# A change to a kernel

A Trainium2 kernel in raw Bass. Each change is traced through the code before it is run; then its result is given, and at the end why.

## The inputs

From the reference program:

~~~python
kernel_name = 'mk_gnn_resnorm_d2_gnn_r8_8e4340'
~~~

The reference program's inputs, by name, type and shape:

~~~text
x: float32 [6250, 256]
src: int32 [106250]
dst: int32 [106250]
edge_attr_256: float32 [106250, 256]
L0_gnn_W1: float32 [256, 256]
L0_gnn_b1: float32 [256]
L0_gnn_W2: float32 [256, 256]
L0_gnn_b2: float32 [256]
L0_gnn_bn1_gamma: float32 [256]
L0_gnn_bn1_beta: float32 [256]
L0_gnn_bn1_mean: float32 [256]
L0_gnn_bn1_var: float32 [256]
L0_gnn_bn2_gamma: float32 [256]
L0_gnn_bn2_beta: float32 [256]
L0_gnn_bn2_mean: float32 [256]
L0_gnn_bn2_var: float32 [256]
L1_gnn_W1m: float32 [256, 256]
L1_gnn_b1m: float32 [256]
L1_gnn_W2m: float32 [256, 256]
L1_gnn_b2m: float32 [256]
L1_gnn_W1u: float32 [256, 512]
L1_gnn_b1u: float32 [512]
L1_gnn_W2u: float32 [512, 256]
L1_gnn_b2u: float32 [256]
L1_gnn_gamma: float32 [256]
L1_gnn_beta: float32 [256]
~~~

## The kernel

This version passes the check below. Parts that the changes do not touch are left out, as marked.

~~~python
from collections import namedtuple
from contextlib import ExitStack
import numpy as np
import concourse.bass as bass
from concourse import mybir
ALU = mybir.AluOpType
ACT = mybir.ActivationFunctionType
AX_X = mybir.AxisListType.X
F32 = mybir.dt.float32
F32R = mybir.dt.float32r
I32 = mybir.dt.int32
P = 128
D = 256
KD = D // P
TILES = 8
PAIRS = TILES // 2
GROUP = TILES * P
# ... lines 18 to 20 left out
ROUND = 16
PER_ROUND = ROUND // PAIRS
ERING = 8
AHEAD = 3
ZBANKS = 4
# ... lines 26 to 32 left out
STAGES_A = dict(xt=-10, xc=0, h=0, hx=1, z1=1, d0=1, d1=2, d2=3, g=3, z2=4, u=7, uT=8, y0=8, y1=9, st=10, dev0=11, dev1=12,
                x1=13, yr=14, xa=15, xb=16, y=16, xab=18)
STAGES_B = dict(xa=0, xb=8, over=-1, q=0, v0=3, g0=4, v1=7, g=8, w0=11, w1=12, r=13, dev0=16, dev1=17, t=20, s=21, ss=24,
                o=33, out=35)
DEV_A, DEV_B = 17, 17
ENDING = 80
NO = -10 ** 6
LAST_A = dict(
    xc=(None, None, -10, -8, -5), h=(None, None, -10, -1, 0), hx=(None, None, -9, -1, 1), z1=(None, None, -9, -1, 1),
    d0=(None, None, 15, NO, NO), d1=(None, None, 15, NO, NO), d2=(None, None, 15, NO, NO),
# ... lines 43 to 49 stand in the diff
    v0=(None, -16, -7, 9, 16), g0=(None, -16, -8, 4, 7), v1=(None, -13, -5, 13, 19), g=(None, -15, -6, 5, 15),
    w0=(None, -12, -2, 17, 20), w1=(None, -11, -1, NO, NO), r=(None, -11, 1, 11, 16), dev0=(None, NO, NO, NO, NO),
    dev1=(None, NO, NO, NO, NO), t=(-16, -3, 4, 12, 18), s=(-14, 2, 6, 14, 20), ss=(-12, 3, 11, 17, 20),
    nb=(1, 9, 15, NO, NO), o=(1, 11, 16, NO, NO), rows=(NO, NO, NO, 20, 20), out=(2, 15, 16, 17, 18))
LAST_SUMS = 7
COPIES = (None, -16, -14, -11, -6, -3, 3)
TURNS = (-16, -14, -12, -8, -3, 0, 10)
ADDITIONS = (-16, -14, -12, -10, -5, -2, 2)
EARLY = 2
# ... lines 59 to 61 left out
Tiles_a = namedtuple("Tiles_a", "xt h xc g u x1 y xa xb")
Tiles_b = namedtuple("Tiles_b", "q g2 r s o xa xb some")
# ... lines 64 to 73 left out
def groups(eng, body, first, stop):
    for i in range(first):
        for q in range(PER_ROUND):
            body(i, q)
    with eng.Fori(0, stop - first) as r:
        for q in range(PER_ROUND):
            body(r + first, q)
def known(n):
    return isinstance(n, int)
def build(nc, x, xT, src, dst, edge, edgeT, w1T, w2T, w1m, w2mT, w1u, w2u, vt, vr, out):
# ... lines 84 to 86 left out
    G = -(-E // GROUP)
    M = G * PAIRS
# ... lines 89 to 91 left out
    R = N // CHUNK
    ROUNDS = R + 1
# ... lines 94 to 98 left out
    assert P <= repeated < 2 * P and M == ROUND * ROUNDS and G > full and KH == 2 * KD and G <= P and CHUNK % 2 == 0 and N % 4 == 2
# ... lines 100 to 102 left out
    LOOP_A, LOOP_B = (3, ROUNDS - 1), (4, ROUNDS - 1)
    A_END, B_END = M + max(LAST_A["degrees"]), M + max(n for places in LAST_B.values() for n in places if n is not None)
    LAST = C - 5
    def due(stage, at, stages, last, i, s):
        places = last.get(stage, (None,) * 5)
        found = []
        if stage in stages:
            q, r = divmod(at + stages[stage], ROUND)
# ... lines 111 to 117 left out
    def last_group(places, i, s):
        found = [G - LAST_SUMS + e for e, n in enumerate(places) if known(i) and n is not None and M + n == i * ROUND + s]
        return divmod(found[0], PER_ROUND) if found else None
# ... lines 121 to 144 left out
    with ExitStack() as ctx:
        def sb(name, shape, dt=F32):
            return ctx.enter_context(nc.sbuf_tensor(name, shape, dt))
        def sem(name):
            return ctx.enter_context(nc.semaphore(name))
        def sems(name, n):
            return [sem(f"{name}{i}") for i in range(n)]
        bank = [ctx.enter_context(nc.psum_tensor(f"bank{i}", [P, 512], F32)) for i in range(8)]
# ... lines 153 to 158 left out
        m_sb = [m_all[:, s, :, 0:D] for s in range(ROUND)]
        with ExitStack() as first:
            def sb_first(name, shape):
                return first.enter_context(nc.sbuf_tensor(name, shape, F32))
# ... lines 163 to 165 left out
        m_hi, m_lo = ([sb(f"{n}{j}", [P, 2 * D], F32R) for j in range(ZBANKS)] for n in ("m_hi", "m_lo"))
        src_p, src_u = sb("src_p", [P, TILES, G], I32), sb("src_u", [P, TILES, G], I32)
        rel_p, rel_u = sb("rel_p", [P, TILES, G]), sb("rel_u", [P, TILES, G])
        src_0 = sb("src_0", [P, 2, TILES], I32)
        sel = [sb(f"sel{s}", [P, TILES, P], F32R) for s in range(2)]
# ... lines 171 to 179 left out
        rel_k = sb("rel_k", [P, TILES])
# ... lines 181 to 222 left out
        def tiles_a(c):
# ... lines 224 to 228 left out
            x1, xa, xb = (m_all[:, i, e:e + 1, 0:D] for i in (12, 13, 14))
            return Tiles_a(xt_x[:, :, n0:n0 + chunks[c][1]], h, xc, g, u, x1, message_rows(e, 4, 1), xa, xb)
# ... lines 231 to 258 left out
        win_in, vt_in, w1m_in, consts_in = map(sem, ("win_in", "vt_in", "w1m_in", "consts_in"))
        src_first, ends_in = sem("src_first"), sems("ends_in", 2)
        consts_made = sem("consts_made")
        tiny = sem("tiny")
        win_ready, win_spread, extent_ready, counted, general_made = map(
            sem, ("win_ready", "win_spread", "extent_ready", "counted", "general_made"))
        ends_ready, lists_turned, lists_made = map(sem, ("ends_ready", "lists_turned", "lists_made"))
        bn_made, acc_zero, w_fused, w_kept = map(sem, ("bn_made", "acc_zero", "w_fused", "w_kept"))
        e_in, m_in = sems("e_in", ERING), sems("m_in", ROUND)
        ez_in, z_out = sems("ez_in", 2), sems("z_out", 2)
        early_in, early_made, early_kept, early_out, early_summed = (
# ... lines 270 to 275 stand in the diff
        waited, iota_put, last_ahead = sem("waited"), sem("iota_put"), sem("last_ahead")
        gen_go, gen_added, gen_rel, gen_sel, gen_seg, gen_copied, gen_turned, gen_acc = map(
            sem, ("gen_go", "gen_added", "gen_rel", "gen_sel", "gen_seg", "gen_copied", "gen_turned", "gen_acc"))
        (xt_in, a_h, a_xc, a_hx, a_z1, a_g, a_z2, a_u, a_uT, a_rs, a_x1, a_xab, a_y, a_yr, a_clear,
         a_dev, xab_out, y_out) = map(sem, (
            "xt_in", "a_h", "a_xc", "a_hx", "a_z1", "a_g", "a_z2", "a_u", "a_uT", "a_rs", "a_x1",
            "a_xab", "a_y", "a_yr", "a_clear", "a_dev", "xab_out", "y_out"))
        (xa_in, xb_in, b_over, b_q, b_v0, b_v, b_g0, b_g, b_w, b_r, b_s, b_nb, b_o, b_dev, o_out) = map(sem, (
            "xa_in", "xb_in", "b_over", "b_q", "b_v0", "b_v", "b_g0", "b_g", "b_w", "b_r", "b_s", "b_nb", "b_o", "b_dev", "o_out"))
        xt_x_in, w2u_in, bias_in = sem("xt_x_in"), sem("w2u_in"), sem("bias_in")
        xa_x_in, xb_x_in, x_dev = sems("xa_x_in", 3), sems("xb_x_in", 3), sems("x_dev", 2)
        last_dev = sems("last_dev", 2)
        eps_added, rooted, x_x1, x_o = map(sem, ("eps_added", "rooted", "x_x1", "x_o"))
# ... lines 289 to 299 left out
        def edge_rows(n):
            g, j = divmod(n, PAIRS)
            rows = edge[first_edge(g):first_edge(g) + GROUP, :].rearrange("(p u) d -> p u d", u=TILES)
# ... lines 303 to 312 left out
        ends_by_psum = PER_ROUND * (ROUNDS - 1)
        def by_sbuf(i, q):
            return PER_ROUND * i + q < 1 or ends_by_psum <= PER_ROUND * i + q < G
        def z_bank(s):
            return bank[4 + s % ZBANKS]
        def e_bank(s):
            return bank[4 + s % 2]
        ahead_bank = bank[6:8]
        def node_bank(c, i):
            if known(c) and c == R + 1 and not i:
                return bank[(G - 2) % 2]
            return bank[(4 + 2 * (c - R) if ending(c) else 2) + i]
        def v_bank(c, half):
            return bank[4 + 2 * (c - R) + half if ending(c) else 3]
        def w_bank(c):
            return v_bank(c, 0)
        def e_used(i, s):
            return 16 * (2 * i + s // ERING + 1)
# ... lines 331 to 336 stand in the diff
            return 32 * i + 32 + 32 * (M // ROUND)
        def whole_message(i, s):
            return known(i) and ROUND * i + s >= M - PAIRS
        def early(i, s):
            return known(i) and ROUND * i + s >= M - EARLY * PAIRS
        def early_tiles(k):
            g, j = G - EARLY + k // 3, k % 3
            first = 2 * j + tile_of(*divmod(PAIRS * g + j, ROUND))
            return g, first, 2 * j + (1 if j == 2 else 2)
# ... lines 346 to 349 left out
        def tile_of(i, s):
            return 1 if known(i) and ROUND * i + s == M - PAIRS else 0
# ... lines 352 to 354 left out
        def _(sp):
            sp.dma_start(src_0[:], src[0:2 * GROUP].rearrange("(g p u) -> p g u", p=P, u=TILES)).then_inc(src_first, 16)
            sp.dma_start(vt_sb[:], vt).then_inc(vt_in, 16)
            for n in range(ERING):
# ... lines 359 to 361 left out
                if n in (1, 5):
                    g = n // PAIRS
                    sp.dma_start(ez_sb[g][:], edge_columns(g, TILES - AHEAD, TILES)).then_inc(ez_in[g], 16)
# ... lines 365 to 369 left out
            def load_again(n, early=False):
                g, j = divmod(n, PAIRS)
# ... lines 372 to 378 left out
                elif j < 3:
                    sp.dma_start(eT_sb[slot], edge_columns(g, 2 * j, 2 * j + (2 if j < 2 else 1))).then_inc(e_in[slot], 16)
                if j == 2:
                    sp.wait_ge(z_out[g % 2], 16 * (g // 2 + 1))
# ... lines 383 to 385 left out
            def store_ahead(g):
                sp.wait_ge(z_kept0, g + 1)
                sp.wait_ge(z_kept, g + 1)
                sp.dma_start(z_dram[g], zc_sb[g % 2][:]).then_inc(z_out[g % 2], 16)
            def edges_first(n):
                g, j = divmod(n, PAIRS)
# ... lines 392 to 397 left out
                if j == 0 and 1 <= g < G - 1:
                    sp.wait_ge(pair_summed, PAIRS * g)
                    sp.dma_start(ez_sb[(g + 1) % 2][:], edge_columns(g + 1, TILES - AHEAD, TILES)
# ... lines 401 to 403 left out
            def edges_second(n, early=False):
                g, j = divmod(n, PAIRS)
# ... lines 406 to 411 left out
            def node_a(i, s):
# ... lines 413 to 421 left out
                for c in due_a("xab", i, s):
                    rows, t = rows_of(c)[0], tiles_a(c)
                    sp.wait_ge(a_xab, 2 * (c + 1))
                    sp.dma_start(node_rows(xa_dram, c), t.xa[0:rows, :, :]).then_inc(xab_out, 16)
                    sp.dma_start(node_rows(xb_dram, c), t.xb[0:rows, :, :]).then_inc(xab_out, 16)
# ... lines 427 to 429 left out
            def node_b(i, s):
                for c in due_b("xa", i, s):
                    rows, t = rows_of(c)[0], tiles_b(c)
                    if ending(c):
                        sp.wait_ge(added, 2 * M - PAIRS)
                    elif c and not apart_b(c):
                        sp.wait_ge(b_r, c)
                    elif not c:
# ... lines 438 to 440 left out
                    sp.dma_start(t.xa[0:rows, :, :], node_rows(xa_dram, c)).then_inc(loaded, 16)
                for c in due_b("xb", i, s):
# ... lines 443 to 445 left out
                    if ending(c):
                        sp.wait_ge(added, 2 * M - PAIRS)
                    loaded = xb_x_in[c - R + 1] if apart_b(c) else xb_in
                    sp.dma_start(t.xb[0:rows, :, :], node_rows(xb_dram, c)).then_inc(loaded, 16)
# ... lines 450 to 478 left out
            with sp.If(is_general > 0):
# ... lines 480 to 482 left out
                for n in range(A_END + 1):
                    node_a(*divmod(n, ROUND))
# ... lines 485 to 488 left out
                for n in range(B_END + 1):
                    node_b(*divmod(n, ROUND))
            with sp.Else():
                for n in range(A_END + 1):
# ... lines 493 to 495 left out
                    node_a(*divmod(n, ROUND))
# ... lines 497 to 499 left out
                for n in range(B_END + 1):
                    edges_second(n, True)
                    early_columns(n)
                    node_b(*divmod(n, ROUND))
            sp.wait_ge(o_out, 16 * C)
        @block.gpsimd
        def _(pool):
            def gather(table, sources, n, first=0):
                g, j = divmod(n, PAIRS)
                for t in range(first, 2):
                    u = 2 * j + t
# ... lines 511 to 517 stand in the diff
            pool.memset(eps[:], EPS).then_inc(consts_made, 1)
            pool.memset(root[:], -0.5).then_inc(consts_made, 1)
            pool.wait_ge(consts_made, 5)
            pool.affine_select(out=ident[:], in_=ident[:], compare_op=ALU.not_equal, fill=1.0, base=0,
                               pattern=[[-1, P]], channel_multiplier=1).then_inc(consts_made, 1)
            pool.wait_ge(src_first, 16)
            for n in range(2 * PAIRS):
                gather(x, lambda g, u: src_0[:, g, u:u + 1], n)
            pool.wait_ge(lists_made, 2)
            for n in range(2 * PAIRS, M):
                if n >= ROUND:
                    pool.wait_ge(pair_summed, n - ROUND + 1)
                gather(x, lambda g, u: src_p[:, u, g:g + 1], n)
            def deviation(m, rows, at, n):
                pool.tensor_tensor(m.ve[0:rows, at], m.mv[0:rows, at, 1], eps[0:rows, at], ALU.add).then_inc(eps_added, 1)
# ... lines 533 to 543 left out
            pool.wait_ge(pair_summed, M)
            pool.wait_ge(y_out, 16 * C)
            for n in range(M):
# ... lines 547 to 549 left out
                if n >= ROUND:
                    pool.wait_ge(added, M + n - ROUND + 1)
                gather(y_dram, lambda g, u: src_u[:, u, g:g + 1], n, tile_of(*divmod(n, ROUND)))
            for k, (c, second) in enumerate(roots):
# ... lines 554 to 560 left out
                elif c == R - 2:
# ... lines 562 to 566 left out
        def _(act):
# ... lines 568 to 583 left out
            def keep_weights():
                act.wait_ge(w_fused, 1)
                for k in range(KD):
                    act.copy(wmu_sb[:, k, :], bank[2 + k][:]).then_inc(w_kept, 1)
            def keep_bias():
                act.wait_ge(w_fused, 2)
                act.copy(bmu[0:1, :], bank[2][0:1, :]).then_inc(w_kept, 1)
            def node_a(i, s):
                for c in due_a("xc", i, s):
                    w, t = span(c)[1], tiles_a(c)
                    if ending(c):
                        act.wait_ge(xt_x_in, 16)
                        act.wait_ge(pair_summed, M - ROUND + (2 if c == R else 2 * PAIRS))
# ... lines 597 to 603 left out
                for c in due_a("g", i, s):
# ... lines 605 to 608 left out
                    for k in range(KD):
                        last = act.activation(t.g[:, k, 0:w], node_bank(c, 0)[:, k * CHUNK:k * CHUNK + w], ACT.Gelu,
                                              bias=b1_f[:, k:k + 1])
                    last.then_inc(a_g, 1)
                for c in due_a("x1", i, s):
# ... lines 614 to 617 left out
                    for b in range(blocks):
                        x1 = node_bank(c, 1)[0:rows, b * D:(b + 1) * D]
                        last = act.activation(x1, x1, ACT.Identity, bias=m.nb[0:rows, b:b + 1], scale=m.rs[0:rows, b:b + 1])
                    last.then_inc(a_x1, 1)
            def node_b(i, s):
# ... lines 623 to 629 left out
                for half, (stage, made, done) in enumerate((("g0", b_v0, b_g0), ("g", b_v, b_g))):
                    for c in due_b(stage, i, s):
# ... lines 632 to 635 left out
                        for k in range(KD):
                            last = act.activation(t.g2[:, half, k, 0:w], v_bank(c, half)[:, k * CHUNK:k * CHUNK + w],
                                                  ACT.Gelu, bias=vec(("b1u_lo", "b1u_hi")[half], k))
                        last.then_inc(done, 1)
# ... lines 640 to 643 left out
                        act.wait_ge(o_out, 16 * c)
                    for b in range(blocks):
                        act_scale = m.rs[0:rows, blocks + b:blocks + b + 1]
                        last = act.activation(t.o[0:rows, b, :], t.s[0:rows, b, :], ACT.Identity,
                                              bias=m.nb[0:rows, b:b + 1], scale=act_scale)
                    last.then_inc(b_o, 1)
            def move_edges(i, s):
                act.wait_ge(e_in[s % ERING], e_used(i, s))
                if not (known(i) and ROUND * i + s < 2):
# ... lines 653 to 658 stand in the diff
                g = PER_ROUND * i + q
                if known(g) and g == G - 1:
                    act.wait_ge(last_ahead, 1)
                else:
                    act.wait_ge(pair_summed, PAIRS * g + 2)
                if not (known(i) and PER_ROUND * i + q < 2):
                    act.wait_ge(z_out[q % 2], 32 * i + 16 * (q // 2))
                act.copy(zc_sb[q % 2][:, 0:2 * D], ahead_bank[0][:]).then_inc(z_kept0, 1)
            def keep_third(i, q):
                g = PER_ROUND * i + q
                act.wait_ge(pair_summed, PAIRS * g + (2 if known(g) and g == G - 1 else PAIRS))
                act.copy(zc_sb[q % 2][:, 2 * D:3 * D], ahead_bank[1][:, 0:D]).then_inc(z_kept, 1)
            def keep_early(k):
                act.wait_ge(early_made, k + 1)
                if k:
                    act.wait_ge(early_out, 16 * k)
                act.copy(early_z, bank[3][:]).then_inc(early_kept, 1)
            def put_z(i, s, taken):
                act.wait_ge(e_in[s % ERING], e_used_again(i, s))
                if not (known(i) and ROUND * i + s < ZBANKS):
                    act.wait_ge(taken, ROUND * i + s - ZBANKS + 1)
                lo = D if s % PAIRS == 2 and not (taken is act_low and early(i, s)) else tile_of(i, s) * D
                if s % PAIRS == 2 and lo:
# ... lines 682 to 687 stand in the diff
                if s % PAIRS == 3 and not (known(i) and ROUND * i + s < ZBANKS):
                    act.wait_ge(pair_summed, M + ROUND * i + s - ZBANKS + 1)
                z, hi = (a[:, tile_of(i, s) * D:2 * D] for a in (z_bank(s), m_hi[s % ZBANKS]))
                if whole_message(i, s):
                    t = tile_of(i, s)
                    act.activation(m_sb[s][:, t:2, :], z.rearrange("p (t d) -> p t d", d=D), ACT.Gelu).then_inc(act_made, 1)
                    return
                act.activation(hi, z, ACT.Gelu).then_inc(act_high, 1)
                act.activation(z, z, ACT.Gelu).then_inc(act_made, 1)
            def copy_sums(first, i, q):
                h = PER_ROUND * i + q
                act.wait_ge(pair_summed, first + PAIRS * h + PAIRS)
                act.copy(sum_n[q % 2][:], bank[q % 2][0:WIN, 0:D + 1]).then_inc(sum_copied, 1)
# ... lines 701 to 715 stand in the diff
                        keep_third(*before)
                    copy_sums(0, *before)
                if known(i) and i * ROUND + s == M + 4:
                    keep_two(*divmod(G - 1, PER_ROUND))
                if known(i) and i == 0:
                    if s == 8:
                        keep_weights()
                    if s == 11:
                        keep_bias()
                node_a(i, s)
            def second_pass(i, s):
                q, j = divmod(s, PAIRS)
                if not known(i) or i * ROUND + s < M:
# ... lines 729 to 733 left out
                    ahead = divmod(ROUND * i + s + 2, ROUND) if known(i) else (i, s)
# ... lines 735 to 744 left out
            def relu_general(i, q):
# ... lines 746 to 749 left out
                keep_third(i, q)
            def gelu_general(i, q):
                for j in range(2, PAIRS):
                    put_z(i, PAIRS * q + j, gen_added)
                for j in range(PAIRS):
                    s = PAIRS * q + j
                    act.wait_ge(gen_added, ROUND * i + s + 1)
                    act.activation(m_sb[s], m_sb[s], ACT.Gelu).then_inc(act_made, 1)
            with act.If(is_general > 0):
                keep_weights()
                keep_bias()
                groups(act, relu_general, 1, ROUNDS)
                rounds(act, node_a, *LOOP_A, A_END)
                groups(act, gelu_general, 1, ROUNDS)
# ... lines 764 to 770 left out
        def _(pe):
            def turn_ends(i, by_place, to):
                rows = ends_f[i].rearrange("g (p u) -> g u p" if by_place else "g (u p) -> g u p", u=TILES)
                for u in range(TILES):
                    last = pe.transpose(bank[to + u // 4][:, u % 4 * G:(u % 4 + 1) * G], rows[:, u, :], ident[0:G, 0:G])
# ... lines 776 to 780 left out
            pe.matmul(bank[4][:, 0:1], ones[:], extent[:, 2:3], start=True, stop=True).then_inc(counted, 1)
# ... lines 782 to 789 left out
            def fuse_weights():
                pe.wait_ge(consts_in, 16 * 6)
                for i in range(KD):
                    for k in range(KD):
                        last = pe.matmul(bank[2 + i][:], w2mT_sb[:, k, i * P:(i + 1) * P], w1u_sb[:, k, :],
                                         start=(k == 0), stop=(k == KD - 1))
                last.then_inc(w_fused, 1)
            def fuse_bias():
                pe.wait_ge(vt_in, 16)
                pe.wait_ge(w_kept, KD)
                for k in range(KD):
                    pe.matmul(bank[2][0:1, :], vec("b2m", k), w1u_sb[:, k, :], start=(k == 0), stop=(k == KD - 1))
                pe.matmul(bank[3][:, 0:D], ones[0:1, :], b2u_row[:].rearrange("a k p -> a (k p)"), start=True, stop=True
                          ).then_inc(w_fused, 1)
            def fuse_norms():
                pe.wait_ge(w_kept, KD + 3)
                pe.wait_ge(bn_made, 1)
                for k in range(KD):
                    pe.matmul(bank[2][:, 0:D], ones[:], w1m_sb[:, k, :], start=(k == 0), stop=(k == KD - 1))
                for m in range(KD):
                    for k in range(KD):
                        last = pe.matmul(bank[2][:, D + m:D + m + 1], w1T_sb[:, k, m * P:(m + 1) * P], bn_c[:, 0, k:k + 1],
# ... lines 812 to 819 left out
            def node_a(i, s):
                for c in due_a("z1", i, s):
                    pe.wait_ge(a_h, c + 1)
                    if ending(c):
                        if c == R:
                            pe.wait_ge(added, M - 1)
                        else:
                            pe.wait_ge(acc_done, G - 1)
                    elif later(c):
# ... lines 829 to 835 left out
                for c in due_a("uT", i, s):
                    rows, blocks = rows_of(c)
                    pe.wait_ge(a_u, c + 1)
                    if ending(c):
                        if c == R:
                            pe.wait_ge(added, M)
# ... lines 842 to 899 left out
            def tile_sums(psum, selection, slot, u):
                return pe.matmul(psum[:, 0:D + 1], selection[:, u, :].bitcast(F32), m_all[:, slot, u % 2, 0:D + 1],
                                 start=(u == 0), stop=(u == TILES - 1), skip_group_check=True)
            def sum_all_windows(h, q):
                pe.sem_inc(gen_go, 1)
                with pe.Fori(0, NW) as k:
# ... lines 906 to 908 left out
                    for u in range(TILES):
                        last = tile_sums(bank[0], sel[0], PAIRS * q + u // 2, u)
                    last.then_inc(gen_seg, 1)
                    pe.wait_ge(gen_copied, n + 1)
                    turn_sums(bank[0], sum_n[0], True).then_inc(gen_turned, 1)
                pe.wait_ge(gen_seg, (h + 1) * NW)
                pe.sem_inc(pair_summed, PAIRS)
            def ahead(i, q, a):
                if a == 0:
                    pe.wait_ge(ez_in[q % 2], ez_used(i, q))
                if a != 1 and not (known(i) and PER_ROUND * i + q < 1):
                    pe.wait_ge(z_kept if a else z_kept0, PER_ROUND * i + q)
                for k in range(KD):
                    last = pe.matmul(ahead_bank[a // 2][:, a % 2 * D:(a % 2 + 1) * D],
                                     ez_sb[q % 2][:, k, a * P:(a + 1) * P],
                                     w1m_sb[:, k, :], start=(k == 0), stop=(k == KD - 1))
                return last
# ... lines 926 to 931 stand in the diff
                if j == 0:
                    if not (known(g) and g < 2):
                        pe.wait_ge(acc_done, g - 1)
                for u in (2 * j, 2 * j + 1):
                    last = tile_sums(bank[q % 2], sel[q % 2], s, u)
                return last
            def turn_group(first, i, q):
                h = first + PER_ROUND * i + q
                pe.wait_ge(sum_copied, h + 1)
# ... lines 941 to 944 left out
                return turn_sums(bank[2 if first else q % 2], sum_n[q % 2], first == 0)
            def product(i, s, taken):
                pe.wait_ge(e_in[s % ERING], e_used_again(i, s))
                if not (known(i) and ROUND * i + s < ZBANKS):
                    pe.wait_ge(taken, ROUND * i + s - ZBANKS + 1)
                for t in range(tile_of(i, s), 2 if s % PAIRS < 2 else 1):
                    for k in range(KD):
                        last = pe.matmul(z_bank(s)[:, t * D:(t + 1) * D], eT_sb[s % ERING][:, k, t * P:(t + 1) * P],
                                         w1m_sb[:, k, :], start=(k == 0), stop=(k == KD - 1))
                last.then_inc(z_made, 1)
            def make_early(k):
                pe.wait_ge(early_in[k % 2], 16 * (k // 2 + 1))
                if k:
                    pe.wait_ge(early_kept, k)
                g, first, last = early_tiles(k)
                for t in range(first, last):
                    for f in range(KD):
                        done = pe.matmul(bank[3][:, t % 2 * D:(t % 2 + 1) * D], early_e[k % 2][:, f, (t - first) * P:(t - first + 1) * P],
                                         w1m_sb[:, f, :], start=(f == 0), stop=(f == KD - 1))
                done.then_inc(early_made, 1)
# ... lines 965 to 971 stand in the diff
                if j % 2 == 0:
                    pe.wait_ge(sel_made, 2 * h + j // 2 + 1)
                if j == 0:
                    if known(h) and h < G + 2:
                        pe.wait_ge(acc_done, G)
                    else:
# ... lines 978 to 983 stand in the diff
                                         start=(u == 1), stop=(u == TILES - 1), skip_group_check=True)
                        continue
                    for part in (m_lo, m_hi):
                        last = pe.matmul(bank[q % 2][:, 0:D], sel[q % 2][:, u, :], part[s % ZBANKS][:, t * D:(t + 1) * D],
                                         start=(u == 2 * j + tile_of(i, s) and j == 0 and part is m_lo), stop=(u == TILES - 1 and part is m_hi),
                                         skip_group_check=True)
                if j == 3:
                    last.then_inc(pair_summed, PAIRS)
                elif early(i, s + PAIRS) and not early(i, s + PAIRS - EARLY * PAIRS):
                    last.then_inc(early_summed, 1)
            def first_pass(i, s):
                q, j = divmod(s, PAIRS)
                before = (i, q - 1) if q else (i - 1, PER_ROUND - 1)
                if not known(i) or i * ROUND + s < M:
# ... lines 998 to 1003 left out
                    if j % 2:
                        last.then_inc(pair_summed, 2)
# ... lines 1006 to 1015 left out
                if known(i) and i * ROUND + s == M + 4:
                    ahead(*divmod(G - 1, PER_ROUND), 1).then_inc(last_ahead, 1)
            def second_pass(i, s):
                q, j = divmod(s, PAIRS)
# ... lines 1020 to 1022 left out
                for e, n in enumerate(LAST_PAIRS):
                    if known(i) and M + n == i * ROUND + s:
                        sums_split(*divmod(M - PAIRS + e, ROUND))
# ... lines 1026 to 1035 left out
            def sums_general(i, q):
                for a in range(AHEAD):
                    ahead(i, q, a)
                pe.wait_ge(act_made, ROUND * i + PAIRS * (q + 1))
                sum_all_windows(PER_ROUND * i + q, q)
            def products_general(i, q):
                for j in range(3):
                    product(i, PAIRS * q + j, gen_added)
                pe.wait_ge(act_made, M + ROUND * i + PAIRS * (q + 1))
# ... lines 1045 to 1050 left out
            with pe.If(is_general > 0):
                pe.wait_ge(win_ready, 1)
                pe.matmul(bank[0][:, 0:G], ones[0:1, :], win_f[:], start=True, stop=True).then_inc(win_spread, 1)
# ... lines 1054 to 1056 left out
                groups(pe, sums_general, 1, ROUNDS)
                rounds(pe, node_a, *LOOP_A, A_END)
                banks_left()
                groups(pe, products_general, 1, ROUNDS)
# ... lines 1061 to 1066 left out
        def _(dve):
# ... lines 1068 to 1077 left out
            def rsqrt_guess(y, v, t, variance):
                yield dve.tensor_scalar(v, variance, EPS, None, ALU.add)
                yield dve.tensor_scalar(t.bitcast(I32), v.bitcast(I32), 1, None, ALU.logical_shift_right)
                yield dve.tensor_scalar(y.bitcast(I32), t.bitcast(I32), -1.0, RSQRT_GUESS, ALU.mult, ALU.add)
            def newton(y, v, t):
                yield dve.tensor_tensor(t, y, y, ALU.mult)
                yield dve.scalar_tensor_tensor(out=t, in0=t, scalar=-0.5, in1=v, op0=ALU.mult, op1=ALU.mult)
                yield dve.scalar_tensor_tensor(out=y, in0=t, scalar=1.5, in1=y, op0=ALU.add, op1=ALU.mult)
            dve.memset(zero[:], 0.0).then_inc(acc_zero, 1)
            for s in range(2):
                dve.memset(sel[s][:, :, WIN:P].bitcast(F32), 0.0)
# ... lines 1089 to 1112 left out
            dve.tensor_tensor(bn_c[:, 1, :], bn_t[:, 1, :], v["bn2_beta"], ALU.add).then_inc(bn_made, 1)
# ... lines 1114 to 1123 left out
            if repeated:
                dve.tensor_scalar(ends_f[0][:, 0:repeated], ends_f[0][:, 0:repeated], repeat[0:G, :], None, ALU.add)
# ... lines 1126 to 1139 left out
            dve.tensor_scalar(general[:], bank[4][:, 0:1], 1.0, None, ALU.min).then_inc(general_made, 1)
            for i, (to, at) in enumerate(((rel_p, 0), (src_p, 2), (rel_u, 6), (src_u, 0))):
                dve.wait_ge(lists_turned, i + 1)
                for half in range(2):
                    last = dve.tensor_copy(to[:, 4 * half:4 * half + 4, :],
                                           bank[at + half][:, 0:4 * G].rearrange("p (u g) -> p u g", g=G))
# ... lines 1146 to 1149 left out
            def keep_rest():
                dve.wait_ge(w_kept, KD + 1)
                dve.tensor_tensor(bmu_lo[:], bank[2][0:1, :], bmu[0:1, :].bitcast(F32), ALU.subtract).then_inc(w_kept, 1)
                dve.tensor_copy(vr_sb[:, len(VR), :], bank[3][:, 0:D]).then_inc(w_kept, 1)
            def keep_norms():
                dve.wait_ge(w_fused, 3)
                dve.tensor_tensor(b1_f[:], bank[2][:, D:D + KD], v["L0_b1"], ALU.add)
                for k in range(KD):
                    dve.scalar_tensor_tensor(out=w1c_sb[:, k, :], in0=bank[2][:, 0:D], scalar=-1.0 / D, in1=w1m_sb[:, k, :],
                                             op0=ALU.mult, op1=ALU.add)
# ... lines 1160 to 1162 left out
            def select(s, positions, t0, t1, numbers=iota):
                return dve.tensor_tensor(sel[s][:, t0:t1, 0:WIN], numbers[:].unsqueeze(1).broadcast_to([P, t1 - t0, WIN]),
                                         positions.broadcast_to([P, t1 - t0, WIN]), ALU.is_equal)
            def selection(rel, first, i, q, pair):
                h = first + PER_ROUND * i + q
                if not pair and not (known(h) and h < 2):
                    dve.wait_ge(pair_summed, PAIRS * h - PAIRS)
# ... lines 1170 to 1174 left out
            def selection_apart(i, q, half):
                h = G + PER_ROUND * i + q
                if not half:
                    dve.wait_ge(pair_summed, PAIRS * h - PAIRS)
# ... lines 1179 to 1182 left out
                select(q % 2, rel_u[:, t0:t1, g:g + 1] if known(g) else rel_u[:, t0:t1, bass.ds(g, 1)], t0, t1,
                       bank[2][:, 0:WIN]).then_inc(sel_made, 1)
            def accumulate(psum, w, rows, done):
                at_w = acc[:, 0:rows, bass.ds(w, WIN)]
                dve.tensor_tensor(at_w, at_w, psum[:, TURN:TURN + rows * WIN].rearrange("p (k n) -> p k n", n=WIN),
                                  ALU.add).then_inc(done, 1)
            def accumulate_group(first, i, q, rows):
# ... lines 1190 to 1194 left out
                elif known(g) and first and g >= G - LAST_SUMS:
                    dve.wait_ge(sum_turned, 2 + g - (G - LAST_SUMS))
                elif first:
                    dve.wait_ge(z_made, 3 * (g + 3) + 2)
                else:
                    dve.wait_ge(pair_summed, PAIRS * (g + 1) + 2)
                if not (known(h) and h < 1):
                    dve.wait_ge(acc_done, h)
                accumulate(bank[2 if first else q % 2], w, rows, acc_done)
            def all_windows(rel, first, i, q, rows):
# ... lines 1205 to 1208 left out
                dve.tensor_tensor(rel_k[:], rel[:, :, bass.ds(g, 1)].rearrange("p u a -> p (u a)"),
                                  win_bc[:, bass.ds(g, 1)].broadcast_to([P, TILES]), ALU.add).then_inc(gen_rel, 1)
                with dve.Fori(0, NW) as k:
                    n = h * NW + k
                    dve.wait_ge(gen_rel, h * (NW + 1) + k + 1)
                    select(0, rel_k[:].unsqueeze(2), 0, TILES).then_inc(gen_sel, 1)
                    dve.wait_ge(gen_sel, n + 1)
                    dve.tensor_scalar(rel_k[:], rel_k[:], float(-WIN), None, ALU.add).then_inc(gen_rel, 1)
                    dve.wait_ge(gen_seg, n + 1)
                    dve.tensor_copy(sum_n[0][:], bank[0][0:WIN, 0:D + 1]).then_inc(gen_copied, 1)
                    dve.wait_ge(gen_turned, n + 1)
                    accumulate(bank[0], k * WIN, rows, gen_acc)
                dve.wait_ge(gen_acc, (h + 1) * NW + 1)
# ... lines 1222 to 1227 stand in the diff
            def add_rows(i, s, in_place, done):
                q, j = divmod(s, PAIRS)
                g = PER_ROUND * i + q
                if in_place and early(i, s):
                    dve.wait_ge(z_put, 2 * (G - EARLY) + ROUND * i + s - (M - EARLY * PAIRS) + 1)
                elif j < 3:
# ... lines 1234 to 1240 stand in the diff
                dve.wait_ge(act_high, ROUND * i + s + 1)
                dve.wait_ge(act_made, M + ROUND * i + s + 1)
                lo, z, hi = (a[:, tile_of(i, s) * D:2 * D] for a in (m_lo[s % ZBANKS], z_bank(s), m_hi[s % ZBANKS]))
                dve.tensor_tensor(lo, z, hi.bitcast(F32), ALU.subtract).then_inc(act_low, 1)
            def statistics(m, values, rows, blocks, at=0):
                for b in range(blocks):
                    last = dve.bn_stats(m.st[0:rows, b, :], values(b))
                yield last
# ... lines 1249 to 1268 left out
            def node_a(i, s):
                for c in due_a("h", i, s):
# ... lines 1271 to 1278 left out
                    for k in range(KD):
                        last = dve.scalar_tensor_tensor(out=t.h[:, k, 0:w], in0=t.xt[:, k, 0:w], scalar=2.0,
                                                        in1=acc[:, k, nodes(c)], op0=ALU.mult, op1=ALU.add)
# ... lines 1282 to 1295 left out
                for c in due_a("hx", i, s):
# ... lines 1297 to 1299 left out
                    for k in range(KD):
                        last = dve.scalar_tensor_tensor(out=t.xc[:, k, 0:w], in0=t.h[:, k, 0:w], scalar=bn_s[:, 1, k:k + 1],
                                                        in1=t.xc[:, k, 0:w], op0=ALU.mult, op1=ALU.add)
                    last.then_inc(a_hx, 1)
                for c in due_a("u", i, s):
# ... lines 1305 to 1309 left out
                    for k in range(KD):
                        last = dve.scalar_tensor_tensor(out=t.u[:, k, 0:w], in0=node_bank(c, 0)[:, k * CHUNK:k * CHUNK + w],
                                                        scalar=bn_s[:, 1, k:k + 1], in1=t.xc[:, k, 0:w],
                                                        op0=ALU.mult, op1=ALU.add)
                    last.then_inc(a_u, 1)
                for c in due_a("st", i, s):
# ... lines 1316 to 1320 left out
                    done = n + 1 if ending(c) or degrees_last(c) else n + 4
                    for k, step in enumerate(statistics(small(c), lambda b: sums_T[0:rows, b * D:(b + 1) * D], rows, blocks)):
                        chain(step, dev, done + k)
# ... lines 1324 to 1333 left out
                for c in due_a("x1", i, s):
                    if ending(c):
                        rows, m = rows_of(c)[0], small(c)
                        dve.wait_ge(rooted, c - R + 2)
                        dve.wait_ge(pair_summed, M)
                        dve.tensor_scalar(tiles_a(c).x1[0:rows, 0, :], node_bank(c, 1)[0:rows, 0:D], m.mv[0:rows, 0, 0:1],
                                          m.rs[0:rows, 0:1], ALU.subtract, ALU.mult).then_inc(x_x1, 1)
                for c in due_a("yr", i, s):
# ... lines 1342 to 1347 left out
                    for b in range(blocks):
                        last = dve.scalar_tensor_tensor(out=tiles_a(c).y[0:rows, b, :],
                                                        in0=node_bank(c, 0)[0:rows, b * D:(b + 1) * D],
                                                        scalar=m.rs[0:rows, b:b + 1], in1=vr_sb[0:rows, VR.index("b1m"), :],
                                                        op0=ALU.mult, op1=ALU.add)
                    last.then_inc(a_yr, 1)
                for stage, name in (("xa", "b2u"), ("xb", "beta")):
                    for c in due_a(stage, i, s):
                        (rows, blocks), t = rows_of(c), tiles_a(c)
                        if ending(c):
                            dve.wait_ge(x_x1, c - R + 1)
                            x1 = t.x1[0:rows, :, :]
                        else:
                            dve.wait_ge(a_x1, c + 1)
                            x1 = node_bank(c, 1)[0:rows, 0:blocks * D].rearrange("p (b d) -> p b d", d=D)
                        if later(c):
                            dve.wait_ge(xab_out, 32 * c)
                        dve.tensor_tensor((t.xa if name == "b2u" else t.xb)[0:rows, :, :], x1, row(name, rows, blocks), ALU.add
                                          ).then_inc(a_xab, 1)
                for c in due_a("degrees", i, s):
                    degrees, (dev, n) = degree_rows(c), dev_a(c)
                    dve.wait_ge(pair_summed, M)
# ... lines 1370 to 1372 left out
            def node_b(i, s):
# ... lines 1374 to 1392 left out
                for c in due_b("r", i, s):
# ... lines 1394 to 1401 left out
                    dve.tensor_tensor(t.r[0:rows, :, :],
                                      w_bank(c)[0:rows, 0:blocks * D].rearrange("p (b d) -> p b d", d=D),
                                      t.xa[0:rows, :, :], ALU.add).then_inc(b_r, 1)
# ... lines 1405 to 1425 left out
                for c in due_b("s", i, s):
# ... lines 1427 to 1435 left out
                    for b in range(blocks):
                        last = dve.scalar_tensor_tensor(out=t.s[0:rows, b, :], in0=t.r[0:rows, b, :],
                                                        scalar=small_b(c).rs[0:rows, b:b + 1], in1=t.xb[0:rows, b, :],
                                                        op0=ALU.mult, op1=ALU.add)
                    last.then_inc(b_s, 1)
                for c in due_b("ss", i, s):
# ... lines 1442 to 1445 left out
                    done = n + (4 if rooted_b(c) else 16)
                    for k, step in enumerate(statistics(small_b(c), lambda b: t.s[0:rows, b, :], rows, blocks, blocks)):
                        chain(step, dev, done + k)
# ... lines 1449 to 1454 left out
            def first_pass_general(i, q):
                for j in range(PAIRS):
                    add_edges(i, PAIRS * q + j)
                all_windows(rel_p, 0, i, q, KD + 1)
            def second_pass_general(i, q):
                for j in range(PAIRS):
                    add_rows(i, PAIRS * q + j, False, gen_added)
                all_windows(rel_u, G, i, q, KD)
                dve.sem_inc(added, PAIRS)
            def first_pass(i, s):
                q, j = divmod(s, PAIRS)
# ... lines 1466 to 1484 left out
            def second_pass(i, s):
                q, j = divmod(s, PAIRS)
# ... lines 1487 to 1489 left out
                if not known(i) or i * ROUND + s < M:
                    add_rows(i, s, True, added)
# ... lines 1492 to 1496 left out
                if known(i) and i == 0 and s == 2:
                    dve.tensor_copy(bank[2][:, 0:WIN], iota[:]).then_inc(iota_put, 1)
# ... lines 1499 to 1501 left out
                if 0 < j < 3 and (not known(i) or i < ROUNDS and not by_sbuf(i, q)):
# ... lines 1503 to 1506 left out
            def node_tiles_left():
                dve.wait_ge(a_clear, C)
                dve.wait_ge(a_xc, C)
                dve.wait_ge(a_z1, C)
                dve.wait_ge(a_z2, C)
                dve.wait_ge(a_y, C)
                dve.wait_ge(z_out[(G - 1) % 2], 16 * (G // 2))
            dve.wait_ge(acc_zero, 2)
            with dve.If(is_general > 0):
                dve.wait_ge(win_spread, 1)
# ... lines 1517 to 1526 stand in the diff
                    selection(rel_p, 0, 0, 0, pair)
                rounds(dve, first_pass, *LOOP_A, A_END)
                node_tiles_left()
                rounds(dve, second_pass, *LOOP_B, B_END)
def kernel(**inputs):
    import concourse.bacc as bacc
    from concourse.bass_utils import run_bass_kernel_spmd
    a = {k: np.asarray(v) for k, v in inputs.items()}
# ... lines 1535 to 1553 left out
~~~

## The check

Each version is built for the chip and then run in the instruction-level simulator with its race detector on. The run must end, and the outputs must be finite and agree with the reference within bounds. A version can fail by a data race, a semaphore race, a deadlock, NaN or inf, wrong values, a read of memory that it has not written, or a refusal by the build. The simulator fills memory that was never written with NaN and refuses most reads of bytes that still belong to an earlier tile.

## Change 1, to the kernel above

~~~diff
--- before.py
+++ after.py
@@ -43,7 +43,7 @@
     g=(None, None, -8, 0, 2), z2=(None, None, -7, 0, 2), u=(None, None, -5, 1, 3),
     uT=(None, None, -5, 1, 3), y0=(None, None, -4, 3, 3), y1=(None, None, -3, NO, NO),
     st=(None, None, -4, 2, 4), dev0=(None, None, NO, NO, NO), dev1=(None, None, -1, NO, NO),
-    x1=(None, -12, 1, 7, 8), yr=(None, None, 3, 5, 6), xa=(None, -10, 12, 13, 14), xb=(None, -9, 12, 13, 14),
+    x1=(None, -12, 1, 7, 8), yr=(None, None, 2, 5, 6), xa=(None, -10, 12, 13, 14), xb=(None, -9, 12, 13, 14),
     degrees=(NO, NO, NO, 15, 16), xab=(None, -6, 12, 13, 14), y=(None, -7, 3, 5, 6))
 LAST_B = dict(
     over=(None, None, -10, NO, NO), xa=(None, None, -9, -2, -2), xb=(None, -9, -16, -2, -2), q=(None, None, -9, 0, 2),
@@ -270,6 +270,7 @@
             sems("early_in", 2), sem("early_made"), sem("early_kept"), sem("early_out"), sem("early_summed"))
         z_kept0, z_kept, z_put = map(sem, ("z_kept0", "z_kept", "z_put"))
         e_moved = sem("e_moved")
+        last_in, half_added, half_made = map(sem, ("last_in", "half_added", "half_made"))
         added, act_made, act_high, act_low, z_made = map(sem, ("added", "act_made", "act_high", "act_low", "z_made"))
         sel_made, pair_summed, sum_copied, sum_turned, acc_done = map(
             sem, ("sel_made", "pair_summed", "sum_copied", "sum_turned", "acc_done"))
@@ -331,6 +332,8 @@
         def e_used_again(i, s):
             each = 32 if s % PAIRS == 2 else 16
             return each * (2 * i) + each * (s // ERING + 1) + 16 * (M // ERING)
+        def last_pair(i, s):
+            return known(i) and ROUND * i + s == M - 1
         def m_used(i):
             return 32 * i + 32
         def m_used_again(i):
@@ -511,7 +514,7 @@
                     pool.indirect_dma_start(
                         out=m_sb[n % ROUND][:, t, :], out_offset=None, in_=table,
                         in_offset=bass.IndirectOffsetOnAxis(ap=sources(g, u), axis=0),
-                    ).then_inc(m_in[n % ROUND], 16)
+                    ).then_inc(last_in if n == M - 1 and t == 0 else m_in[n % ROUND], 16)
             pool.iota(iota_i[:], pattern=[[1, WIN]], base=0, channel_multiplier=0).then_inc(consts_made, 1)
             pool.iota(place[:], pattern=[[1, 1]], base=0, channel_multiplier=1).then_inc(consts_made, 1)
             pool.memset(ident[:], 0.0).then_inc(consts_made, 1)
@@ -653,6 +656,12 @@
                     act.wait_ge(added, ROUND * i + s - 1)
                 act.copy(e_bank(s)[:], e_all[:, s % ERING, :]).then_inc(e_moved, 1)
             def relu(i, s):
+                if last_pair(i, s):
+                    act.wait_ge(half_added, 1)
+                    act.activation(m_sb[s][:, 0:1, :], m_sb[s][:, 0:1, :], ACT.Relu).then_inc(half_made, 1)
+                    act.wait_ge(added, M)
+                    act.activation(m_sb[s][:, 1:2, :], m_sb[s][:, 1:2, :], ACT.Relu).then_inc(act_made, 1)
+                    return
                 act.wait_ge(added, ROUND * i + s + 1)
                 act.activation(m_sb[s], m_sb[s], ACT.Relu).then_inc(act_made, 1)
             def keep_two(i, q):
@@ -682,6 +691,14 @@
                     act.wait_ge(z_made, 3 * (PER_ROUND * i + s // PAIRS) + 3)
                 act.copy(z_bank(s)[:, lo:2 * D], e_all[:, s % ERING, lo:2 * D]).then_inc(z_put, 1)
             def gelu(i, s):
+                if last_pair(i, s):
+                    act.wait_ge(pair_summed, 2 * M - ZBANKS)
+                    z = z_bank(s)[:].rearrange("p (t d) -> p t d", d=D)
+                    act.wait_ge(half_added, 2)
+                    act.activation(m_sb[s][:, 0:1, :], z[:, 0:1, :], ACT.Gelu).then_inc(half_made, 1)
+                    act.wait_ge(added, 2 * M)
+                    act.activation(m_sb[s][:, 1:2, :], z[:, 1:2, :], ACT.Gelu).then_inc(act_made, 1)
+                    return
                 act.wait_ge(added, M + ROUND * i + s + 1)
                 if early(i, s) and s % PAIRS < 3:
                     act.wait_ge(early_summed, (ROUND * i + s - M) // PAIRS * 3 + 3 * EARLY + s % PAIRS + 1)
@@ -701,15 +718,15 @@
             def first_pass(i, s):
                 if not known(i) or i * ROUND + s < M:
                     relu(i, s)
+                if last_pair(i, s):
+                    act.wait_ge(z_out[(G - 1) % 2], 16 * ((G - 1) // 2))
+                    keep_third(*divmod(G - 1, PER_ROUND))
                 after = (i, s + 2) if s + 2 < ROUND else (i + 1, s + 2 - ROUND)
                 if not known(i) or ROUND * after[0] + after[1] < M:
                     move_edges(*after)
                 q, j = divmod(s, PAIRS)
                 if j == 3 and (not known(i) or PER_ROUND * i + q < G - 1):
                     keep_two(i, q)
-                if known(i) and i * ROUND + s == M - 2:
-                    act.wait_ge(z_out[q % 2], 32 * i + 16 * (q // 2))
-                    keep_third(i, q)
                 before = (i, q - 1) if q else (i - 1, PER_ROUND - 1)
                 if j == 0 and (not known(i) or 0 <= PER_ROUND * before[0] + before[1] < G):
                     if not (known(i) and i * ROUND + s == M):
@@ -926,6 +943,11 @@
             def sums(i, s):
                 q, j = divmod(s, PAIRS)
                 g = PER_ROUND * i + q
+                if last_pair(i, s):
+                    pe.wait_ge(half_made, 1)
+                    tile_sums(bank[q % 2], sel[q % 2], s, TILES - 2)
+                    pe.wait_ge(act_made, M)
+                    return tile_sums(bank[q % 2], sel[q % 2], s, TILES - 1)
                 pe.wait_ge(act_made, ROUND * i + s + 1)
                 if j % 2 == 0:
                     pe.wait_ge(sel_made, 2 * g + j // 2 + 1)
@@ -965,7 +987,9 @@
             def sums_split(i, s):
                 q, j = divmod(s, PAIRS)
                 h = G + PER_ROUND * i + q
-                if whole_message(i, s):
+                if last_pair(i, s):
+                    pe.wait_ge(half_made, 2)
+                elif whole_message(i, s):
                     pe.wait_ge(act_made, M + ROUND * i + s + 1)
                 else:
                     pe.wait_ge(act_low, ROUND * i + s + 1)
@@ -978,6 +1002,8 @@
                         pe.wait_ge(sum_copied, h - 1)
                 for t in range(tile_of(i, s), 2):
                     u = 2 * j + t
+                    if last_pair(i, s) and t:
+                        pe.wait_ge(act_made, 2 * M)
                     if whole_message(i, s):
                         last = pe.matmul(bank[q % 2][:, 0:D], sel[q % 2][:, u, :].bitcast(F32),
                                          m_sb[s][:, t, :],
@@ -1222,6 +1248,12 @@
                 dve.sem_inc(acc_done, 1)
             def add_edges(i, s):
                 dve.wait_ge(e_moved, ROUND * i + s + 1)
+                if last_pair(i, s):
+                    dve.wait_ge(last_in, 16)
+                    dve.tensor_tensor(m_sb[s][:, 0, :], e_bank(s)[:, 0:D], m_sb[s][:, 0, :], ALU.add).then_inc(half_added, 1)
+                    dve.wait_ge(m_in[s], m_used(i) - 16)
+                    dve.tensor_tensor(m_sb[s][:, 1, :], e_bank(s)[:, D:2 * D], m_sb[s][:, 1, :], ALU.add).then_inc(added, 1)
+                    return
                 dve.wait_ge(m_in[s], m_used(i))
                 dve.tensor_tensor(m_sb[s], e_bank(s)[:].rearrange("p (t d) -> p t d", d=D), m_sb[s], ALU.add
                                   ).then_inc(added, 1)
@@ -1234,7 +1266,16 @@
                     dve.wait_ge(z_made, 3 * g + j + 1)
                 if j >= 2 and not (in_place and early(i, s)):
                     dve.wait_ge(z_put, 2 * g + j - 1)
-                dve.wait_ge(m_in[s], m_used_again(i) - 16 * tile_of(i, s))
+                if last_pair(i, s):
+                    z = z_bank(s)[:].rearrange("p (t d) -> p t d", d=D)
+                    dve.wait_ge(last_in, 32)
+                    dve.tensor_tensor((z if in_place else m_sb[s])[:, 0, :], z[:, 0, :], m_sb[s][:, 0, :], ALU.add
+                                      ).then_inc(half_added, 1)
+                    dve.wait_ge(m_in[s], m_used_again(i) - 32)
+                    dve.tensor_tensor((z if in_place else m_sb[s])[:, 1, :], z[:, 1, :], m_sb[s][:, 1, :], ALU.add
+                                      ).then_inc(done, 1)
+                    return
+                dve.wait_ge(m_in[s], m_used_again(i) - 16 * tile_of(i, s) - (16 if s == ROUND - 1 else 0))
                 z, m = z_bank(s)[:].rearrange("p (t d) -> p t d", d=D)[:, tile_of(i, s):2, :], m_sb[s][:, tile_of(i, s):2, :]
                 dve.tensor_tensor(z if in_place else m, z, m, ALU.add).then_inc(done, 1)
             def low_part(i, s):
@@ -1517,10 +1558,14 @@
                 link(dve.tensor_copy(win_bc[:], bank[0][:, 0:G]))
                 keep_rest()
                 keep_norms()
-                groups(dve, first_pass_general, 1, ROUNDS)
+                groups(dve, first_pass_general, 1, ROUNDS - 1)
+                for q in range(PER_ROUND):
+                    first_pass_general(ROUNDS - 1, q)
                 rounds(dve, node_a, *LOOP_A, A_END)
                 node_tiles_left()
-                groups(dve, second_pass_general, 1, ROUNDS)
+                groups(dve, second_pass_general, 1, ROUNDS - 1)
+                for q in range(PER_ROUND):
+                    second_pass_general(ROUNDS - 1, q)
                 rounds(dve, node_b, *LOOP_B, B_END)
             with dve.Else():
                 for pair in range(PAIRS):
~~~

### Trace

1. The diff, hunk by hunk.
- `LAST_A`: `yr` place 2 moves from 3 to 2.
- New semaphores `last_in`, `half_added`, `half_made`; helper `last_pair` (known i, n = M−1, so s = 15, q = 3, j = 3, i = ROUNDS−1).
- Pool `gather`: tile 0 of n = M−1 increments `last_in` instead of `m_in[15]`, in both passes.
- ACT `relu` and `gelu`: last pair split per tile; touches `m_sb[15]`, `z_bank(15)` = bank[7].
- ACT `first_pass`: `keep_third(G−1)` moves from step M−2 to step M−1; touches bank[7], `zc_sb`, `z_out`, `z_kept`.
- PE `sums`, `sums_split`: last pair waits per tile.
- DVE `add_edges`, `add_rows`: last pair split; `m_in[15]` wait lowered by 16 in pass two.
- DVE general branch: last round peeled out of `Fori`.

2. Counts of `m_in[15]`. With r = ROUNDS, `M == ROUND * ROUNDS`. Pass one gives 32 per round, but only 16 in round r−1: total 32r−16. The wait `m_used(i) - 16` = 32(r−1)+32−16 = 32r−16 matches. Pass two, round i < r−1: the total is 32r−16+32(i+1), and the wait is `m_used_again(i) - 16` = 32i+32+32r−16; equal (`tile_of` is 0 at s = 15). Round r−1: total 64r−32; wait `m_used_again(i) - 32` = 64r−32. `last_in` reaches 16 in pass one, 32 in pass two, as waited. Can two gathers share a value of `last_in`? The second follows `pool.wait_ge(pair_summed, M)`, long after the first is consumed. The Trainium skill, "DMA: Bandwidth & Descriptors", warns that only a full count means the data landed; each wait here is a full count. The counts agree.

3. `half_added`, `half_made`, `added`, `act_made` in pass one. DVE writes `m_sb[15][:,0]`, +1 on `half_added`; ACT waits 1, applies Relu, +1 on `half_made`; PE waits 1. Tile 1: `added` reaches M, ACT waits M, `act_made` reaches M, PE waits M. Totals are unchanged. `tile_sums` with u = 6, 7 reads `m_all[:, 15, 0]` and `[:, 15, 1]`; `stop` on u = 7. The skipped waits in `sums` are for even j and j = 0, neither applies at j = 3. Operands: one PSUM input (`e_bank(15)` = bank[5]) and SBUF, legal for DVE.

4. Moved `keep_third(G−1)`. The `z_out` value: old 32(r−1)+16·1 = 32r−16; new 16·((4r−1)//2) = 16(2r−1), the same, on `z_out[1]`. It reads `ahead_bank[1][:, 0:D]` = bank[7] after `pair_summed >= PAIRS*g + 2` = M−2. One step later on ACT, after the wait for `added >= M`. Its consumers wait on `z_kept`; `store_ahead` is a wait-then-DMA on SP. Is bank[7] overwritten before this read? At the ending, `node_bank(R+1, 1)` = bank[7]; z1 for that chunk waits `acc_done >= G-1`, which follows `copy_sums` of group G−2 at ACT step M−4, earlier than both the old and new place. The `uT` waits that write bank[7] for c = R+1 are left out (lines 842 on). Its input `a_u` depends on ACT stage `g` (places −8, 0, 2) and `xc`, the last ones at M+2, M−5, so ACT's later activation follows the copy, as the passing version also relied on queue position or an unseen wait. For chunk R, `node_bank` is banks 4 and 5, guarded by `added`. No printed line breaks the order. A cycle? `keep_third` waits on PE progress up to pair M−3 only, and no DVE or PE step before M−1 waits on `z_kept` = G in the printed code (`ahead(G−1, 2)` waits G−1).

5. `yr` from 3 to 2. For the third-last chunk, `y0` is at −4, `st` at −4, `y1` at −3, `dev1` at −1, `x1` at 1, `y` at 3. `yr` at 2 reads `node_bank(c,0)` and `m.rs`, both made earlier, and `y` at 3 still follows it. The waits of `yr` (1342–1347) are left out. Neighbouring chunks have `yr` earlier and at 5, so the order of `a_yr` increments holds. DVE `u` at 1 and 3, `st` at 2 belong to other chunks in banks 4–7.

6. Pass two, last pair, bank[7] = `z_bank(15)`. ACT `put_z` copies the whole `z_bank(s)[:, lo:2*D]` and DVE waits `z_put`. Then DVE issues two in-place adds: columns 0:256 (+1 `half_added`, value 2), then after `m_in[15]`, columns 256:512 (+1 `added`, value 2M). ACT waits `half_added >= 2` and reads `z[:, 0:1, :]`, bank[7] columns 0:256, all 128 partitions. What orders this read against the second DVE add, which reads and writes bank[7] columns 256:512? ACT's `wait_ge(added, 2 * M)` stands after the first Gelu, not before it. DVE's second add waits only on `m_in[15]`. The earlier `pair_summed >= 2M - ZBANKS` concerns group G−2. Nothing orders the two. The Trainium skill, "PSUM — Partial Sum Buffer", states that any two engines on one bank and quadrant collide even at disjoint columns, ScalarE read with VectorE access included. Both start right after the first add completes, so they are concurrent by design. `add_rows(i, s, True, added)` has `in_place` True, and i is known in round r−1 since `LOOP_B` stops at ROUNDS−1. This is a PSUM bank conflict.

7. Does pass one have the same conflict? There ACT's Relu works on SBUF `m_sb[15][:,0]` while DVE reads bank[5] and writes `m_sb[15][:,1]`: disjoint SBUF bytes. ACT `move_edges` is skipped once `after` reaches M. `keep_third` reads bank[7], not bank[5]. PE sums go to bank[1]. Pass one is clean of it.

8. PE `sums_split` last pair: waits `half_made >= 2`, reads `m_sb[15][:,0]`, then `act_made >= 2M` before t = 1. ACT writes `m_sb[15][:,0]` after DVE's read of it (`half_added` 2). Ordered. `early(i, 15)` is true but `s % PAIRS < 3` is false, so no early wait was dropped from `gelu`.

9. General branch. DVE now has known i in round r−1, while ACT and PE run `groups(..., 1, ROUNDS)` with unknown i, so `last_pair` is false there and they wait on `added` or `gen_added`, incremented by the second add, which follows the first on DVE. Known i also makes `tile_of` 1 at n = M−4 on DVE, matching the Pool gather that skips tile 0. `all_windows` uses `bass.ds(g, 1)` with an integer g; lines 1205–1208 are left out. `half_added` increments there have no waiter. This branch runs only when `is_general > 0`; no build refusal is evident in printed lines.

10. Weighing. Counts close in steps 2, 3 and 8, and no deadlock was found. The one fault traced to printed lines is step 6: the ACT Gelu on bank[7] columns 0:256 against the DVE add on bank[7] columns 256:512, unordered on every schedule. The step 4 order on bank[7] rests partly on unseen lines and ranks below it. The bytes in step 6 are disjoint, so a pass is possible if the detector tracked bytes only, but the check counts bank conflicts as races. The forecast is a data race in PSUM bank 7 at the end of pass two.

Verdict before the run: it fails with a data race (chance of passing: 36 in 100).

### Result

The version failed with a data race.

~~~text
PsumBankConflict: PSUM bank conflict (core 0): Activation READ(bank7) and the earlier DVE WRITE(bank7) both use PSUM bank 7, partitions 0-31, and nothing orders them: the earlier instruction is DVE instruction #3649 and engine Activation is only synchronized with DVE instructions through #3648.
Prior Instruction I-22126 : DVE TensorTensor wait:S[m_in15]>=1632 out=[dt.float32@bank7_set+256:[[512, 128], [1, 256]]] in=[dt.float32@bank7_set+256:[[512, 128], [1, 256]], dt.float32@m_all_set+8060:[[8320, 128], [1, 256]]] op=AluOpType.add  update:S[added]++1
Current Instruction I-13801 : ACT Activation wait:S[half_added]>=2 out=[dt.float32@m_all_set+7800:[[8320, 128], [1, 256]]] in=[dt.float32@bank7_set:[[512, 128], [1, 256]], 0, 1, 0] func=ActivationFunctionType.Gelu  update:S[half_made]++1
~~~

## Trying a fix

Step 6 found it: DVE #3649 is the second add, waiting `m_in15` >= 1632 (64*26-32), while ACT's first Gelu waits only `half_added` >= 2. Both touch bank 7. The repair sends both sums to `m_sb[15]`, so ACT leaves that bank and both halves stay split.

~~~diff
--- before.py
+++ after.py
@@ -694,9 +694,8 @@
                 if last_pair(i, s):
                     act.wait_ge(pair_summed, 2 * M - ZBANKS)
-                    z = z_bank(s)[:].rearrange("p (t d) -> p t d", d=D)
                     act.wait_ge(half_added, 2)
-                    act.activation(m_sb[s][:, 0:1, :], z[:, 0:1, :], ACT.Gelu).then_inc(half_made, 1)
+                    act.activation(m_sb[s][:, 0:1, :], m_sb[s][:, 0:1, :], ACT.Gelu).then_inc(half_made, 1)
                     act.wait_ge(added, 2 * M)
-                    act.activation(m_sb[s][:, 1:2, :], z[:, 1:2, :], ACT.Gelu).then_inc(act_made, 1)
+                    act.activation(m_sb[s][:, 1:2, :], m_sb[s][:, 1:2, :], ACT.Gelu).then_inc(act_made, 1)
                     return
                 act.wait_ge(added, M + ROUND * i + s + 1)
@@ -1270,8 +1269,8 @@
                     z = z_bank(s)[:].rearrange("p (t d) -> p t d", d=D)
                     dve.wait_ge(last_in, 32)
-                    dve.tensor_tensor((z if in_place else m_sb[s])[:, 0, :], z[:, 0, :], m_sb[s][:, 0, :], ALU.add
+                    dve.tensor_tensor(m_sb[s][:, 0, :], z[:, 0, :], m_sb[s][:, 0, :], ALU.add
                                       ).then_inc(half_added, 1)
                     dve.wait_ge(m_in[s], m_used_again(i) - 32)
-                    dve.tensor_tensor((z if in_place else m_sb[s])[:, 1, :], z[:, 1, :], m_sb[s][:, 1, :], ALU.add
+                    dve.tensor_tensor(m_sb[s][:, 1, :], z[:, 1, :], m_sb[s][:, 1, :], ALU.add
                                       ).then_inc(done, 1)
                     return
~~~

After the patch, only DVE reads bank 7 for the last pair; ACT reads and writes disjoint halves of `m_sb[15]`, each after its own add. No semaphore count, wait or allocation changes. Each DVE write follows its gather, and PE still waits on `half_made` and `act_made`. The remaining risk is a fault in the final node stages that the stop in the run concealed, since many of their waits are left out. A pass is likely. Chance of passing: 84 in 100.

The patched version passed the check.

The run confirms that sending the last pair's sums through `m_sb[15]` removes the conflict, and the end of pass two that the first stop had concealed passes too; the patched version was not run on a chip. The patch cures the fault. It gives up only the in-place write to `z_bank(15)`; the split halves and their overlap stay. No other place that needs mending shows in the printed lines. The hunks for `keep_third`, `yr` and the peeled loops were not tested alone.

## Why change 1 failed

The deciding rule is in the Trainium skill, "PSUM — Partial Sum Buffer": two engines on one bank and quadrant collide even at disjoint columns. In the kernel before the change, one add covered both tiles and the Gelu waited for `added`.

A chip would be harmed whenever the two instructions overlap: the page reports status 1004 and mostly wrong data for colliding reads, while a write that collides only with a read landed intact (not run).

The trace in hindsight. Step 6 decided it, down to the engines, the bank and the misplaced `added` wait. Steps 2, 3 and 7 hold: the counts close, and pass one runs clean.

Step 5 is false in one detail: it puts the `u` stages of the other chunks in banks 4–7, but for chunk R+1 `u` reads `node_bank(c, 0)`, which is `bank[(G - 2) % 2]`, bank 0 since G = 4r is even. The slip does not touch the verdict, since `yr` of the third-last chunk likely reads bank 2.

Step 6's "concurrent by design" overstates the timing: the second add also waits on `m_in[15]`, so overlap is possible rather than certain.

Steps 4, 5 and 9 rested partly on left-out lines. The patched version keeps the moved `keep_third`, `yr` at 2 and the peeled loops, and its run raised no failure. The peeled loops stand only in the general branch, so the pass may say nothing about how they run. Step 10's doubt about byte-only tracking is settled: the detector tracks banks.

To carry over. When an instruction on a PSUM tile is split into halves so that another engine can start on the first half, check whether both halves lie in one bank and share a 32-partition quadrant. If they do, the consumer's access and the producer's second half must be ordered, whichever goes first, or one of the two must use SBUF, another bank or another quadrant instead.
